# A change to a kernel

A Trainium2 kernel in Tile for eight cores. Each change is traced through the code before it is run; then its result is given, and at the end why.

## The inputs

From the reference program:

~~~python
kernel_name = 'mk_sandwich_d1_jaxref_r4_ea11cb'
~~~

The reference program's inputs, by name, type and shape, before any split over the cores:

~~~text
L0_attn_x: bfloat16 [4, 2048, 256]
L0_attn_weight_qkv: bfloat16 [256, 768]
L0_attn_out_w: bfloat16 [256, 256]
L0_attn_out_b: bfloat16 [256]
L0_ffn_W_r: bfloat16 [256, 256]
L0_ffn_W_k: bfloat16 [256, 256]
L0_ffn_W_v: bfloat16 [256, 256]
L0_ffn_mu_r: bfloat16 [256]
L0_ffn_mu_k: bfloat16 [256]
~~~

## The kernel

This version passes the check below.

~~~python
import numpy as np
import concourse.bass as bass
from concourse import mybir
from concourse.libnrt import PhysicalAddress, get_dma_mask_from_physical, logical_to_physical_core_id
F32 = mybir.dt.float32
BF16 = mybir.dt.bfloat16
I32 = mybir.dt.int32
ACT = mybir.ActivationFunctionType
ALU = mybir.AluOpType
AX = mybir.AxisListType
PE, DVE, POOL, ACTE, SP = (mybir.EngineType.PE, mybir.EngineType.DVE, mybir.EngineType.Pool,
                           mybir.EngineType.Activation, mybir.EngineType.SP)
def input_shard_spec():
    return {"L0_attn_x": (("core_a", "core_b"), "hbm", None)}
def route(arm, target):
    base = arm.logical - arm.logical % 8
    odd = arm.node_id_4 & 1
    src = logical_to_physical_core_id(arm.logical, odd, trn_type="TRN2")
    dst = logical_to_physical_core_id(base + target, odd, trn_type="TRN2")
    return PhysicalAddress.from_phys(dst).pnc, arm.pa.rid, get_dma_mask_from_physical(src, dst)
def engines(mask):
    return bin(mask).count("1")
KEYS = {
    'st16a': 58.9, 'mv16a': 47, 'st10a': 53.2, 'st12a': 61.7, 'st13a': 62.5, 'wT0a': 59, 'wT3a': -99,
    'vo6a': -129.5, 'q0a': -93.8, 'q2a': -130, 'acc1b': 24, 'acc1c': 3, 's24a': 23.5, 'acc2c': -1002.1,
    's29a': 27.5, 's30a': 12.5, 'b0a': -998.8, 'k0a': 22.5, 'k1b': 27, 'k2b': 27, 'r2b': -1004.6, 'v2a': 17.5,
    'y2a': 17.5,
}
class Plan:
    LATENCY = {(PE, PE): 0.0, (DVE, DVE): 0.127, (ACTE, ACTE): 0.153, (POOL, DVE): 0.08, (POOL, POOL): 0.1}
    def __init__(self, slots, free, keys, patience):
        self.keys, self.patience, self.counts = keys, patience, {}
        self.slots = {tag: [None] * n for tag, n in slots.items()}
        self.free = dict(free)
        self.ops, self.writers, self.users, self.tags = [], {}, {}, {}
    def given(self, t, *names):
        for name in names:
            self.writers[name] = [dict(eng=None, end=t)]
    def op(self, eng, dur, key, fn, r=(), w=(), new=None, lag=0.0, other=None):
        o = dict(ways=[(eng, dur, fn)] + ([other] if other else []), key=key, new=new, lag=lag, end=None, n=len(self.ops),
                 deps=[d for name in r for d in self.writers[name]])
        if new:
            self.tags[new[0]] = new[1]
            w = tuple(w) + (new[0],)
        for name in w:
            self.writers.setdefault(name, []).append(o)
        if w:
            name = w[0] if isinstance(w[0], str) else "%s%s" % w[0]
            self.counts[name] = self.counts.get(name, -1) + 1
            o["label"] = name + "abcdefgh"[self.counts[name]]
            o["key"] = self.keys.get(o["label"], key)
        for name in set(r) | set(w):
            if name in self.tags:
                self.users.setdefault(name, []).append(o)
        self.ops.append(o)
    def ready(self, o, eng):
        t = self.free.get(eng, 0.0)
        for d in o["deps"]:
            if d["end"] is None:
                return None
            gap = 0.0 if d["eng"] is None else self.LATENCY.get((d["eng"], eng), 0.2 if d["eng"] == PE else 0.16)
            t = max(t, d["end"] + o["lag"] + gap)
        if o["new"]:
            for d in self.users.get(self.slots[o["new"][1]][0], ()):
                if d["end"] is None:
                    return None
                t = max(t, d["end"] + (0.0 if d["eng"] == eng else 0.16))
        return t
    def emit(self):
        todo, done = self.ops, []
        self.ops = []
        while todo:
            cands = []
            for o in todo:
                ways = [(t + way[1], t, way) for way in o["ways"] for t in (self.ready(o, way[0]),) if t is not None]
                if ways:
                    cands.append(min(ways, key=lambda v: v[:2]) + (o,))
            _, first, way, f = min(cands, key=lambda c: (c[1], c[3]["key"]))
            on_pe, others, margin = self.patience[0]
            limit = first + (on_pe if way[0] == PE else others) * way[1]
            _, start, way, o = min((c for c in cands if c[2][0] == way[0] and
                                    (c[1] <= first or c[1] < limit and c[3]["key"] < f["key"] - margin)),
                                   key=lambda c: (c[3]["key"], c[3]["n"]))
            o["eng"], o["start"], o["end"], o["fn"] = way[0], start, start + way[1], way[2]
            self.free[o["eng"]] = o["end"]
            if o["new"]:
                q = self.slots[o["new"][1]]
                q.pop(0)
                q.append(o["new"][0])
            todo.remove(o)
            done.append(o)
        self.patience = self.patience[1:]
        for o in sorted(done, key=lambda o: o["start"]):
            o["fn"]()
def kernel(tc, ins, outs):
    nc = tc.nc
    x = ins["L0_attn_x"]
    out = outs[0]
    EPS = 1e-5
    ORDER = [4, 5, 6, 7, 0, 1, 2, 3]
    Q_LIMIT = 3.0
    UNIT = 2.0 ** -10
    eps_col = [207.0 / 4096.0]
    eps_col.append(round((256.0 * EPS - eps_col[0] ** 2) ** 0.5 * 2 ** 14) / 2 ** 14)
    with (
        tc.sbuf_pool(name="sb", bufs=1) as sb,
        tc.sbuf_pool(name="wk", bufs=8) as wk,
        tc.sbuf_pool(name="pp", bufs=6) as pp,
        tc.psum_pool(name="ps", bufs=2) as ps,
        tc.psum_pool(name="pm", bufs=4) as pm,
    ):
        xk_o = sb.tile([128, 2, 8, 128], BF16, name="xk_o")
        xk_p = sb.tile([128, 2, 8, 128], BF16, name="xk_p")
        v_o = sb.tile([128, 8, 258], BF16, name="v_o")
        v_p = sb.tile([128, 8, 258], BF16, name="v_p")
        bnd = sb.tile([128, 256], BF16, name="bnd")
        group = {j: 5 if j == 6 else j for j in range(8)}
        recv = {j: sb.tile([128, 8, 2 if j == 5 else 1, 256], BF16, name="recv%d" % j) for j in set(group.values())}
        y_out = {j: sb.tile([128, 2 if j == 5 else 1, 256], BF16, name="y%d" % j) for j in set(group.values())}
        x_sb = sb.tile([128, 8, 256], BF16, name="x_sb")
        wqkv = sb.tile([128, 2, 768], BF16, name="wqkv")
        wo = sb.tile([128, 2, 256], BF16, name="wo")
        wf = sb.tile([128, 3, 2, 256], BF16, name="wf")
        b_t = sb.tile([128, 2, 128], BF16, name="b_t")
        mu_bf = sb.tile([128, 2, 2], BF16, name="mu_bf")
        mu = sb.tile([128, 2, 2], F32, name="mu")
        nu = sb.tile([128, 2, 2], F32, name="nu")
        warm = sb.tile([128, 512], BF16, name="warm")
        ident = sb.tile([128, 128], BF16, name="ident")
        drop = sb.tile([128, 2, 256], BF16, name="drop")
        drop_k = sb.tile([128, 2, 256], BF16, name="drop_k")
        cent = sb.tile([128, 2, 256], BF16, name="cent")
        sign = sb.tile([128, 2], BF16, name="sign")
        mu_bc = sb.tile([128, 2, 2, 128], BF16, name="mu_bc")
        sel = sb.tile([128, 128], BF16, name="sel")
        ones = sb.tile([128, 128], BF16, name="ones")
        mhalf = sb.tile([128, 16], F32, name="mhalf")
        xn = sb.tile([128, 8, 256], BF16, name="xn")
        mv1 = sb.tile([128, 8, 2], F32, name="mv1")
        rs1 = sb.tile([128, 8], F32, name="rs1")
        wT = sb.tile([128, 4, 2, 256], BF16, name="wT")
        G = sb.tile([128, 2, 256], BF16, name="G")
        Wvo = sb.tile([128, 2, 256], BF16, name="Wvo")
        QgT = sb.tile([128, 2, 8, 128], BF16, name="QgT")
        wfT = sb.tile([128, 3, 2, 256], BF16, name="wfT")
        wmix = sb.tile([128, 2, 2, 2, 256], BF16, name="wmix")
        x1 = sb.tile([128, 8, 256], BF16, name="x1")
        xn1T = sb.tile([128, 2, 9, 128], BF16, name="xn1T")
        xr = x[0].rearrange("(p j) c -> p j c", j=8)
        wqkv_d = ins["L0_attn_weight_qkv"].rearrange("(a p) d -> p a d", p=128)
        nc.sync.dma_start(out=x_sb[:, 4:6, :], in_=xr[:, 4:6, :])
        nc.scalar.dma_start(out=wqkv[:, :, 0:512], in_=wqkv_d[:, :, 0:512])
        nc.sync.dma_start(out=x_sb[:, 6:8, :], in_=xr[:, 6:8, :])
        nc.sync.dma_start(out=x_sb[:, 0:4, :], in_=xr[:, 0:4, :])
        nc.scalar.dma_start(out=wqkv[:, :, 512:768], in_=wqkv_d[:, :, 512:768])
        nc.scalar.dma_start(out=wo[:], in_=ins["L0_attn_out_w"].rearrange("(a p) d -> p a d", p=128))
        nc.gpsimd.memset(b_t[:], 0.0)
        nc.gpsimd.memset(mhalf[:], -0.5)
        nc.gpsimd.memset(xn[:, :, 255:256], UNIT)
        nc.gpsimd.memset(v_o[:, :, 256:257], eps_col[0])
        nc.gpsimd.memset(v_o[:, :, 257:258], eps_col[1])
        with nc.allow_non_contiguous_dma(reason="small vectors, one element per partition"):
            nc.sync.dma_start(out=b_t[:, :, 127:128], in_=ins["L0_attn_out_b"].rearrange("(a p o) -> p a o", p=128, o=1))
            nc.sync.dma_start(out=mu_bf[:, 0, :], in_=ins["L0_ffn_mu_r"].rearrange("(a p) -> p a", p=128))
            nc.sync.dma_start(out=mu_bf[:, 1, :], in_=ins["L0_ffn_mu_k"].rearrange("(a p) -> p a", p=128))
        for i, n in enumerate(("L0_ffn_W_r", "L0_ffn_W_k", "L0_ffn_W_v")):
            nc.sync.dma_start(out=wf[:, i], in_=ins[n].rearrange("(a p) d -> p a d", p=128))
        pid = nc.sync.partition_id()
        manual = tc.manual_schedule(engines={PE, DVE, POOL, ACTE, SP})
        manual.__enter__()
        nc.vector.memset(warm[:], 0.0)
        nc.vector.memset(drop[:], 0.0)
        nc.vector.memset(ident[:], 0.0)
        nc.vector.memset(bnd[0:1, :], 0.0)
        nc.vector.memset(cent[:], -1.0 / 256.0)
        nc.vector.memset(ones[:], 1.0)
        nc.vector.memset(sel[:], 0.0)
        def diagonal(ap, n, fill):
            nc.gpsimd.affine_select(out=ap, in_=ap, compare_op=ALU.not_equal, fill=fill, base=0,
                                    pattern=[[-1, n]], channel_multiplier=1)
        diagonal(drop[:, 0, 0:128], 128, 1.0)
        diagonal(drop[:, 1, 128:255], 127, 1.0)
        nc.gpsimd.affine_select(out=drop[:, 1, 0:255], in_=drop[:, 1, 0:255], compare_op=ALU.not_equal, fill=-1.0,
                                base=-127, pattern=[[0, 255]], channel_multiplier=1)
        diagonal(ident[:], 128, 1.0)
        nc.vector.tensor_copy(out=drop_k[:], in_=drop[:])
        nc.vector.memset(drop_k[:, :, 255:256], 1.0 / 16.0)
        def last_row(ap, fill):
            nc.gpsimd.affine_select(out=ap, in_=ap, compare_op=ALU.not_equal, fill=fill, base=-127, pattern=[[0, 1]],
                                    channel_multiplier=1)
        last_row(drop_k[:, 1, 255:256], -255.0 / 16.0)
        nc.gpsimd.memset(sign[:], 1.0)
        last_row(sign[:, 1:2], -1.0 + 2.0 ** -8)
        wps = pm.tile([128, 512], F32, name="warm_ps", tag="m")
        for _ in range(6):
            nc.tensor.matmul(wps[:], lhsT=warm[:, 0:128], rhs=warm[:], start=True, stop=True)
        cc_ctx = tc.collective(replica_groups=[list(range(8))],
                               shared_outs=[xk_p[:], v_p[:], bnd[0:1, :]] + [r[:] for r in recv.values()], sems=10)
        cc = cc_ctx.__enter__()
        s_xk, s_v, s_bnd, *s_out = cc.sems
        def pow_half(dst, var, n):
            nc.gpsimd.tensor_tensor(out=dst, in0=var, in1=mhalf[:, :n], op=ALU.pow)
        plan = Plan({"s": 2, "acc": 2, "m": 4}, {PE: 3.3, DVE: 2.3, ACTE: 3.6, POOL: 3.7},
                    KEYS, [(0.3, 0.0, 0.4), (0.3, 0.0, 5.0)])
        op = plan.op
        T = {}
        for t, names in ((2.38, ("x4", "x5")), (3.32, ("w0", "w1")), (3.65, ("x6", "x7")), (4.1, ("w2",)),
                         (4.86, ("x0", "x1", "x2", "x3")), (5.3, ("w3",)), (5.5, ("b_t",)), (7.0, ("wf",))):
            plan.given(t, *names)
        def psum(name, shape, dtype=F32):
            T[name] = (pm if plan.tags[name] == "m" else ps).tile(shape, dtype, name=name[0] + "_ps", tag=plan.tags[name])
            return T[name]
        def chain(dst, terms, start=True, stop=True):
            for i, (l, r) in enumerate(terms):
                nc.tensor.matmul(dst, lhsT=l, rhs=r, start=(start and i == 0), stop=(stop and i == len(terms) - 1))
        def keys(g, k):
            return (xk_o, v_o, (4, 0)[g] + k) if g < 2 else (xk_p, v_p, (4, 0)[g - 2] + k)
        def scores(i, t, g):
            for k in range(4):
                xk, _, kt = keys(g, k)
                chain(T["s", i][:, k, :], [(xk[:, c, kt, :], QgT[:, c, t, :]) for c in range(2)])
        def qk(i, t, g):
            psum(("s", i), [128, 4, 128])
            scores(i, t, g)
        def evacuate(key, dst, name, scale=1.0, eng=None, w=(), dve_time=0.598):
            def on_act():
                nc.scalar.activation(out=dst, in_=T[name][:], func=ACT.Copy, scale=scale)
            def on_dve():
                nc.vector.tensor_scalar(dst, T[name][:], scale, None, ALU.mult)
            act, dve = (ACTE, 0.478, on_act), (DVE, dve_time, on_dve)
            op(*(dve if eng == DVE else act)[:2], key, (dve if eng == DVE else act)[2], r=[name], w=w,
               other=dve if eng is None else None)
        def stats1(p0, key):
            def bn(p):
                T["st1", p] = wk.tile([128, 6], F32, name="st1")
                nc.vector.bn_stats(out=T["st1", p][:], in_=x_sb[:, p, :])
            def ve():
                T["ve1", p0] = wk.tile([128, 2], F32, name="ve1")
                nc.vector.tensor_scalar(T["ve1", p0][:], mv1[:, p0:p0 + 2, 1], EPS, None, ALU.add)
            for p in (p0, p0 + 1):
                op(DVE, 0.335, key, lambda p=p: bn(p), r=["x%d" % p], w=[("st1", p)])
            for p in (p0, p0 + 1):
                op(DVE, 0.075, key - 30, lambda p=p: nc.vector.bn_aggr(out=mv1[:, p, :], in_=T["st1", p][:]), r=[("st1", p)],
                   w=[("mv1", p0)])
            op(DVE, 0.07, key - 30, ve, r=[("mv1", p0)], w=[("ve1", p0)])
            op(POOL, 0.664, key, lambda: pow_half(rs1[:, p0:p0 + 2], T["ve1", p0][:], 2), r=[("ve1", p0)], w=[("rs1", p0)])
            for p in (p0, p0 + 1):
                op(DVE, 0.256, key, lambda p=p: nc.vector.tensor_scalar(xn[:, p, 0:255], x_sb[:, p, 0:255], mv1[:, p, 0:1],
                                                                        rs1[:, p:p + 1], ALU.subtract, ALU.mult),
                   r=[("rs1", p0)], w=[("xn", p0)])
        def xT(p0, key):
            def transposes():
                pt = psum(("xt", p0), [128, 2, 2, 128], BF16)
                for p in range(2):
                    for c in range(2):
                        nc.tensor.transpose(out=pt[:, c, p, :], in_=xn[:, p0 + p, c * 128:(c + 1) * 128], identity=ident[:])
            op(PE, 0.264, key, transposes, r=[("xn", p0)], new=(("xt", p0), "m"))
            evacuate(key, xk_o[:, :, p0:p0 + 2, :], ("xt", p0), w=[("xk", p0), "xk"], dve_time=0.331)
        def weight_T(i, src, rhs, tag, key, r):
            def mm():
                pt = psum(("wT", i), [128, 2, 256])
                for k in range(2):
                    chain(pt[:, k, :], [(src[:, a, k * 128:(k + 1) * 128], rhs[:, a, :]) for a in range(2)])
            op(PE, (0.85, 0.85, 0.43, 0.43)[i], key, mm, r=r, new=(("wT", i), tag))
            evacuate(key, wT[:, i], ("wT", i), eng=ACTE if i < 2 else None, w=[("w", i)])
        def contract_d(dst, name, i0, i1, scale, bias, key, r=()):
            def mm():
                pt = psum((name, 0), [128, 2, 256])
                for a in range(2):
                    chain(pt[:, a, :], [(wT[:, i0, d, a * 128:(a + 1) * 128], wT[:, i1, d, :]) for d in range(2)],
                          stop=not (bias and a == 1))
                if bias:
                    chain(pt[:, 1, :], [(b_t[:, e, :], cent[:, e, :]) for e in range(2)], start=False)
            op(PE, 0.43 + 0.27 * bias, key, mm, r=[("w", i0), ("w", i1)] + list(r), new=((name, 0), "m"))
            evacuate(key, dst[:], (name, 0), scale, w=[name])
        def qg(p0, key):
            def mm():
                qp = psum(("q", p0), [128, 2, 2, 128])
                for c2 in range(2):
                    chain(qp[:, c2], [(G[:, c1, c2 * 128:(c2 + 1) * 128], xk_o[:, c1, p0:p0 + 2, :]) for c1 in range(2)])
            op(PE, 0.524, key, mm, r=[("xk", p0), "G"], new=(("q", p0), "m"))
            evacuate(key, QgT[:, :, p0:p0 + 2, :], ("q", p0), w=[("Q", p0)])
        def guard(p0, key, eng, e, dur):
            def square():
                T["sq1", p0] = wk.tile([128, 2, 2, 128], BF16, name="q_sq")
                eng.tensor_tensor(out=T["sq1", p0][:], in0=QgT[:, :, p0:p0 + 2, :], in1=QgT[:, :, p0:p0 + 2, :], op=ALU.mult)
            def norm():
                n_ps = psum(("n", 0), [128, 8]) if first else T["n", 0]
                for t in range(2):
                    chain(n_ps[:, p0 + t:p0 + t + 1], [(T["sq1", p0][:, c, t, :], sign[:, c:c + 1]) for c in range(2)])
            first = p0 == 4
            op(e, dur, key, square, r=[("Q", p0)], w=[("sq1", p0)])
            if first:
                op(PE, 0.09, key, norm, r=[("sq1", p0)], new=(("n", 0), "acc"))
            else:
                op(PE, 0.09, key, norm, r=[("sq1", p0), ("n", 0)], w=[("n", 0)])
        def vproj(p0, tag, key, eng=None):
            def mm():
                vp = psum(("vo", p0), [128, 2, 256])
                for p in range(2):
                    chain(vp[:, p, :], [(xk_o[:, c, p0 + p, :], Wvo[:, c, :]) for c in range(2)])
            op(PE, 0.524, key, mm, r=[("xk", p0), "Wvo"], new=(("vo", p0), tag))
            evacuate(key, v_o[:, p0:p0 + 2, 0:256], ("vo", p0), eng=eng, w=["v"])
        def exchange(dst, src, sem):
            for arm in tc.SwitchCoreId([POOL], n=512):
                pnc, rid, mask = route(arm, arm.logical % 8 ^ 1)
                cc.remote_dma(dst, src, remote_sem=sem, pid=pnc, routing_id=rid, dma_engine_mask=mask)
                cc.wait_inc(sem, engines(mask), acquire=[dst])
        def wf_T(i):
            def mm():
                pt = psum(("wf", i), [128, 2, 256], BF16)
                for a in range(2):
                    for k in range(2):
                        nc.tensor.transpose(out=pt[:, k, a * 128:(a + 1) * 128], in_=wf[:, i, a, k * 128:(k + 1) * 128],
                                            identity=ident[:])
            op(PE, 0.264, 1.5 + i, mm, r=["wf"], new=(("wf", i), "m"))
            evacuate(1.5 + i, wfT[:, i], ("wf", i), w=["wfT%d" % i], dve_time=0.331)
        def centre():
            for a in range(2):
                diagonal(cent[:, a, a * 128:(a + 1) * 128], 128, 255.0 / 256.0)
        def scale_bias():
            nc.gpsimd.tensor_scalar(b_t[:, :, 127], b_t[:, :, 127], 1.0 / UNIT, 0.0, ALU.mult, ALU.add)
        def worst():
            T["n_max"] = sb.tile([128, 1], F32, name="n_max")
            nc.vector.tensor_reduce(out=T["n_max"][:], in_=T["n", 0][:], axis=AX.X, op=ALU.max)
        def compare():
            T["over"] = sb.tile([128, 1], BF16, name="over")
            nc.vector.tensor_scalar(T["over"][:], T["n_max"][:], Q_LIMIT, None, ALU.is_gt)
        def count():
            chain(psum(("o", 0), [128, 1])[0:1, :], [(T["over"][:], ones[:, 0:1])])
        flag = sb.tile([1, 1], I32, name="flag")
        op(POOL, 0.48, -98, centre, w=["cent"])
        op(POOL, 0.16, -90, scale_bias, r=["b_t"], w=["b_t"])
        for i, p0 in enumerate((4, 6, 0, 2)):
            stats1(p0, -100 + i)
            xT(p0, -50 + i)
        weight_T(0, wqkv[:, :, 0:256], drop, "s", -60, ["w0"])
        weight_T(1, wqkv[:, :, 256:512], drop_k, "s", -60, ["w1"])
        contract_d(G, "G", 0, 1, 1.0 / 16.0, False, -55)
        weight_T(2, wqkv[:, :, 512:768], drop, "acc", 45, ["w2"])
        weight_T(3, wo, cent, "acc", 46, ["w3", "cent"])
        contract_d(Wvo, "Wvo", 2, 3, 1.0, True, 47, r=["b_t"])
        for i, p0 in enumerate((4, 6, 0, 2)):
            qg(p0, -45 + i)
            guard(p0, i, nc.vector, DVE, 0.335)
            vproj(p0, "m", 60 + i)
        op(POOL, 0.4, -50, lambda: exchange(xk_p[:], xk_o[:], s_xk), r=["xk"])
        op(POOL, 0.4, 9, lambda: exchange(v_p[:], v_o[:], s_v), r=["v"])
        op(DVE, 0.075, -40, worst, r=[("n", 0)], w=["n_max"])
        op(DVE, 0.07, -40, compare, r=["n_max"], w=["over"])
        op(PE, 0.05, -40, count, r=["over"], new=(("o", 0), "acc"))
        op(DVE, 0.065, -40, lambda: nc.vector.tensor_copy(out=flag[:], in_=T["o", 0][0:1, :]), r=[("o", 0)], w=["flag"])
        for i in range(2):
            op(PE, 0.53, 70 + i, lambda i=i: qk(i, 4, i), r=["xk", ("Q", 4)], new=(("s", i), "s"))
        plan.emit()
        taken = max(plan.writers["flag"][-1]["end"] + 0.82, plan.free[PE] + 0.3)
        plan.free.update({e: max(plan.free[e], taken + (0.15 if e == ACTE else 0.0)) for e in (PE, DVE, ACTE)})
        unsafe = nc.values_load(flag[0:1, 0:1], engines=[PE, DVE], min_val=0, max_val=128,
                                skip_runtime_bounds_check_because="a count of at most 128 partitions")
        with tc.If(unsafe > 0):
            for t in range(8):
                mx = wk.tile([128, 4], F32, name="mx")
                for g in range(4):
                    s_ps = ps.tile([128, 4, 128], F32, name="f_ps", tag="acc")
                    xk = (xk_o, xk_p)[g // 2]
                    for c in range(2):
                        nc.tensor.matmul(s_ps[:], lhsT=QgT[:, c, t, :], rhs=xk[:, c, 4 * (g % 2):4 * (g % 2) + 4, :],
                                         start=(c == 0), stop=(c == 1))
                    nc.vector.tensor_reduce(out=mx[:, g:g + 1], in_=s_ps[:], axis=AX.XY, op=ALU.max)
                m1 = wk.tile([128, 1], F32, name="m1")
                nc.vector.tensor_reduce(out=m1[:], in_=mx[:], axis=AX.X, op=ALU.max)
                nc.vector.tensor_scalar(sel[:, 127:128], m1[:], -1.0 / UNIT, None, ALU.mult)
                m_ps = ps.tile([128, 128], F32, name="m_ps", tag="acc")
                nc.tensor.matmul(m_ps[:], lhsT=sel[:], rhs=ident[:], start=True, stop=True)
                nc.vector.tensor_tensor(out=QgT[:, 1, t, :], in0=QgT[:, 1, t, :], in1=m_ps[:], op=ALU.add)
            for i in range(2):
                scores(i, 4, i)
        of = out.rearrange("b s c -> (b s) c").rearrange("(r p j) c -> p r j c", r=8, p=128, j=8)
        LAST, FOLDED, LATE = -1000.0, (1, 2), 80.0
        def small(name):
            T[name] = wk.tile([128, 1], F32, name=name[0])
            return T[name]
        def work(name, shape):
            T[name] = wk.tile(shape, BF16, name=name[0])
            return T[name]
        def attention(i, t, g):
            def exp():
                T["p", i] = pp.tile([128, 4, 128], BF16, name="pT")
                nc.scalar.activation(out=T["p", i][:], in_=T["s", i][:], func=ACT.Exp)
            def pv():
                acc = psum(("acc", t), [128, 512]) if g == 0 else T["acc", t]
                for k in range(4):
                    _, v, kt = keys(g, k)
                    nc.tensor.matmul(acc[:, 0:258], lhsT=T["p", i][:, k, :], rhs=v[:, kt, 0:258],
                                     start=(g == 0 and k == 0), stop=(g == 3 and k == 3))
            if i > 1:
                op(PE, 0.53, i - 2.1, lambda: qk(i, t, g), new=(("s", i), "s"))
            op(ACTE, 0.478, i, exp, r=[("s", i)], w=[("p", i)])
            if g == 0:
                op(PE, 0.53, i, pv, r=[("p", i)], new=(("acc", t), "acc"))
            else:
                op(PE, 0.53, i, pv, r=[("p", i), ("acc", t)], w=[("acc", t)])
        def exchange_boundary():
            xn1 = T["xn1", 7]
            for arm in tc.SwitchCoreId([POOL], n=512):
                rank = arm.logical % 8
                if rank % 2 == 0:
                    pnc, rid, mask = route(arm, rank ^ 1)
                    cc.remote_dma(bnd[0:1, :], xn1[127:128, :], remote_sem=s_bnd, pid=pnc, routing_id=rid,
                                  dma_engine_mask=1)
                else:
                    cc.wait_inc(s_bnd, 1, acquire=[bnd[0:1, :]])
        def send(j0, n, sem, key):
            def transfer():
                for arm in tc.SwitchCoreId([POOL], n=512):
                    rank = arm.logical % 8
                    if rank:
                        pnc, rid, mask = route(arm, 0)
                        cc.remote_dma(recv[j0][:, rank], y_out[j0][:], remote_sem=sem, pid=pnc,
                                      routing_id=rid, dma_engine_mask=mask)
                    else:
                        base = arm.logical - rank
                        odd = arm.node_id_4 & 1
                        ph = [logical_to_physical_core_id(base + r, odd, trn_type="TRN2") for r in range(8)]
                        total = sum(engines(get_dma_mask_from_physical(ph[r], ph[0])) for r in range(1, 8))
                        cc.wait_inc(sem, total, acquire=[recv[j0][:]])
            def own():
                queue.dma_start(out=of[:, 0, j0:j0 + n, :], in_=y_out[j0][:])
            def others():
                nc.sync.dma_start(out=of[:, 1:8, j0:j0 + n, :], in_=recv[j0][:, 1:8], cond=(pid == 0))
            ys = [("y", j) for j in range(j0, j0 + n)]
            op(POOL, 0.4, key, transfer, r=ys, w=[("sent", j0)])
            queue = nc.scalar if j0 in (2, 3, 4) else nc.sync
            op(ACTE if j0 in (2, 3, 4) else SP, 0.1 if j0 in (2, 3, 4) else 0.4, LATE if j0 in (2, 3, 4) else 0, own, r=ys)
            op(SP, 0.4, 0, others, r=[("sent", j0)], w=[("stored", j0)], lag=2.6)
        def post(t, e):
            last = t == 3
            k = LAST if last else e
            def acc():
                return T["acc", t][:, 0:256]
            op(ACTE, 0.357, k, lambda: nc.scalar.activation(out=work(("sq", t), [128, 258])[:], in_=T["acc", t][:, 0:258],
                                                            func=ACT.Square, scale=1.0 / 16.0, accum_out=small(("v2", t))[:]),
               r=[("acc", t)], w=[("v2", t)])
            op(POOL, 0.505, k, lambda: pow_half(small(("rs", t))[:], T["v2", t][:], 1), r=[("v2", t)], w=[("rs", t)])
            if last:
                def covariance():
                    nc.vector.scalar_tensor_tensor(out=work(("xu", t), [128, 256])[:], in0=T["xc", t][:], scalar=1.0,
                                                   in1=acc(), op0=ALU.mult, op1=ALU.mult, accum_out=small(("c2", t))[:])
                op(DVE, 0.256, 3, lambda: nc.vector.tensor_scalar(work(("xc", t), [128, 256])[:], x_sb[:, t, :], mv1[:, t, 0:1],
                                                                  2.0 / 256.0, ALU.subtract, ALU.mult), w=[("xc", t)])
                op(DVE, 0.07, 3, lambda: nc.vector.tensor_scalar(small(("vx", t))[:], mv1[:, t, 1:2], 1.0 + EPS, None, ALU.add),
                   w=[("vx", t)])
                op(DVE, 0.335, k, covariance, r=[("v2", t), ("acc", t), ("xc", t)], w=[("c2", t)])
                op(DVE, 0.13, k + 1, lambda: nc.vector.tensor_scalar(small(("el", t))[:], T["acc", t][:, 256:257],
                                                                 T["acc", t][:, 256:257], -EPS / eps_col[0] ** 2, ALU.mult,
                                                                 ALU.mult), r=[("v2", t), ("acc", t)], w=[("el", t)])
                op(DVE, 0.13, k, lambda: nc.vector.scalar_tensor_tensor(out=small(("q", t))[:], in0=T["rs", t][:],
                                                                        scalar=T["el", t][:], in1=T["c2", t][:],
                                                                        op0=ALU.mult, op1=ALU.add),
                   r=[("rs", t), ("el", t), ("c2", t)], w=[("q", t)])
                op(DVE, 0.13, k, lambda: nc.vector.scalar_tensor_tensor(out=small(("ve", t))[:], in0=T["q", t][:],
                                                                        scalar=T["rs", t][:], in1=T["vx", t][:],
                                                                        op0=ALU.mult, op1=ALU.add),
                   r=[("rs", t), ("q", t), ("vx", t)], w=[("ve", t)])
            op(DVE, 0.396, k + 40 * last, lambda: nc.vector.scalar_tensor_tensor(out=x1[:, t, :], in0=acc(), scalar=T["rs", t][:],
                                                                     in1=x_sb[:, t, :], op0=ALU.mult, op1=ALU.add),
               r=[("acc", t), ("rs", t)], w=[("x1", t)])
            if not last:
                statistics("a", t, k, lambda: x1[:, t, :], ("x1", t), EPS)
            op(POOL, 0.505, k, lambda: pow_half(small(("rs3", t))[:], T["ve", t][:], 1), r=[("ve", t)], w=[("rs3", t)])
            op(DVE, 0.256, k, lambda: nc.vector.tensor_scalar(work(("xn1", t), [128, 256])[:], x1[:, t, :],
                                                              mv1[:, t, 0:1] if last else T["mva", t][:, 0:1],
                                                              T["rs3", t][:], ALU.subtract, ALU.mult),
               r=[("x1", t), ("rs3", t)], w=[("xn1", t)])
            if t == 7:
                op(POOL, 0.4, k, exchange_boundary, r=[("xn1", t)], w=["bnd"])
            def transposes():
                pt = psum(("xT", t), [128, 2, 128], BF16)
                for c in range(2):
                    nc.tensor.transpose(out=pt[:, c, :], in_=T["xn1", t][:, c * 128:(c + 1) * 128], identity=ident[:])
            op(PE, 0.132, k, transposes, r=[("xn1", t)], new=(("xT", t), "m"))
            op(ACTE, 0.264, k, lambda: nc.scalar.copy(out=xn1T[:, :, t + 1, :], in_=T["xT", t][:]),
               r=[("xT", t)], w=[("xn1T", t + 1)],
               other=(DVE, 0.2, lambda: nc.vector.tensor_copy(out=xn1T[:, :, t + 1, :], in_=T["xT", t][:])) if t < 4 else None)
            if t == 7:
                op(ACTE, 0.264, k + 2, lambda: nc.scalar.copy(out=xn1T[:, :, 0, 1:128], in_=T["xT", t][:, :, 0:127]),
                   r=[("xT", t)], w=[("xn1T", 0)])
        def statistics(tag, t, k, src, name, eps):
            def aggr():
                T["mv" + tag, t] = wk.tile([128, 2], F32, name="mv" + tag)
                nc.vector.bn_aggr(out=T["mv" + tag, t][:], in_=T["st" + tag, t][:])
            def stats():
                T["st" + tag, t] = wk.tile([128, 6], F32, name="st" + tag)
                nc.vector.bn_stats(out=T["st" + tag, t][:], in_=src())
            ve = "ve" if tag == "a" else "vf"
            op(DVE, 0.335, k, stats, r=[name], w=[("st" + tag, t)])
            op(DVE, 0.075, min(k, LAST + 1) if t < 5 else k, aggr, r=[("st" + tag, t)], w=[("mv" + tag, t)])
            op(DVE, 0.07, min(k, LAST + 1) if t < 5 else k, lambda: nc.vector.tensor_scalar(small((ve, t))[:], T["mv" + tag, t][:, 1:2], eps, None, ALU.add),
               r=[("mv" + tag, t)], w=[(ve, t)])
        def boundary_column():
            def column():
                bp = psum(("b", 0), [128, 2])
                for c in range(2):
                    nc.tensor.matmul(bp[:, c:c + 1], lhsT=bnd[0:1, c * 128:(c + 1) * 128], rhs=ones[0:1, 0:1],
                                     start=True, stop=True)
            op(PE, 0.13, 25, column, r=["bnd"], new=(("b", 0), "m"), lag=4.0)
            op(ACTE, 0.06, 25, lambda: nc.scalar.copy(out=xn1T[:, :, 0, 0:1], in_=T["b", 0][:].unsqueeze(2)),
               r=[("b", 0)], w=[("xn1T", 0)])
        def gate(t, k):
            last = t in (3, 4)
            def v():
                vp = psum(("v", t), [128, 256])
                chain(vp[:], [(T["ka", t][:, c, :], wfT[:, 2, c, :]) for c in range(2)])
            op(PE, 0.263, k, v, r=[("ka", t), "wfT2"], new=(("v", t), "m"))
            op(DVE, 0.335, k, lambda: nc.vector.scalar_tensor_tensor(out=work(("z", t), [128, 256])[:], in0=T["th", t][:],
                                                                     scalar=1.0, in1=T["v", t][:], op0=ALU.add, op1=ALU.mult),
               r=[("th", t), ("v", t)], w=[("z", t)])
            statistics("f", t, k, lambda: T["z", t][:], ("z", t), 4 * EPS)
            op(POOL, 0.505, k, lambda: pow_half(small(("rs4", t))[:], T["vf", t][:], 1), r=[("vf", t)], w=[("rs4", t)])
            if last:
                op(DVE, 0.196, k + 10, lambda: nc.vector.tensor_scalar(work(("zc", t), [128, 256])[:], T["z", t][:],
                                                                       T["mvf", t][:, 0:1], None, ALU.subtract),
                   r=[("z", t), ("mvf", t)], w=[("zc", t)])
                op(DVE, 0.396, k, lambda: nc.vector.scalar_tensor_tensor(out=y_out[group[t]][:, t - group[t], :], in0=T["zc", t][:],
                                                                         scalar=T["rs4", t][:], in1=x1[:, t, :],
                                                                         op0=ALU.mult, op1=ALU.add),
                   r=[("zc", t), ("rs4", t), ("x1", t)], w=[("y", t)])
                return
            if t < 3:
                k = LAST + (45, 2, 3)[t]
            def normalized(eng):
                return lambda: eng.tensor_scalar(work(("yn", t), [128, 256])[:], T["z", t][:], T["mvf", t][:, 0:1],
                                                 T["rs4", t][:], ALU.subtract, ALU.mult)
            op(DVE, 0.256, k, normalized(nc.vector), r=[("z", t), ("rs4", t)], w=[("yn", t)])
            def residual(eng):
                return lambda: eng.tensor_tensor(out=y_out[group[t]][:, t - group[t], :], in0=T["yn", t][:], in1=x1[:, t, :], op=ALU.add)
            if t < 3:
                op(DVE, 0.202, k, residual(nc.vector), r=[("yn", t), ("x1", t)], w=[("y", t)],
                   other=(POOL, 0.623, residual(nc.gpsimd)))
            else:
                op(POOL, 0.623, k, residual(nc.gpsimd), r=[("yn", t), ("x1", t)], w=[("y", t)])
        def relu_square(t, k):
            def relu(eng):
                dst, src = work(("kr", t), [128, 2, 128]), T["k", t]
                if eng == DVE:
                    nc.vector.tensor_scalar(dst[:], src[:], 0.0, None, ALU.max)
                else:
                    nc.scalar.activation(out=dst[:], in_=src[:], func=ACT.Relu)
            def square(eng):
                dst, src = work(("ka", t), [128, 2, 128]), T["kr", t]
                if eng == DVE:
                    nc.vector.tensor_tensor(out=dst[:], in0=src[:], in1=src[:], op=ALU.mult)
                else:
                    nc.scalar.activation(out=dst[:], in_=src[:], func=ACT.Square)
            either = t in (1, 2, 3, 4)
            op(ACTE, 0.264, k, lambda: relu(ACTE), r=[("k", t)], w=[("kr", t)],
               other=(DVE, 0.331, lambda: relu(DVE)) if either else None)
            op(ACTE, 0.307, k, lambda: square(ACTE), r=[("kr", t)], w=[("ka", t)],
               other=(DVE, 0.202, lambda: square(DVE)) if either else None)
        def tanh(t, k, src=None):
            op(ACTE, 0.264, k, lambda: nc.scalar.activation(out=work(("th", t), [128, 256])[:], in_=T["r", t][:], func=ACT.Tanh,
                                                            scale=0.5), r=[src or ("r", t)], w=[("th", t)])
        def ffn(t, k):
            xp, xc = xn1T[:, :, t, :], xn1T[:, :, t + 1, :]
            xs = [("xn1T", t), ("xn1T", t + 1)]
            def both(ap):
                return ap.unsqueeze(1).to_broadcast([128, 2, 2, 128])
            if t in FOLDED:
                def kmm(w):
                    kp = psum(("k", t), [128, 2, 128]) if w else T["k", t]
                    for e in range(2):
                        chain(kp[:, e, :], [(wmix[:, 1, w, c, e * 128:(e + 1) * 128], (xc, xp)[w][:, c, :]) for c in range(2)],
                              start=(w == 1 and e == 0), stop=(w == 0 and e == 1))
                def rmm(w):
                    rp = psum(("r", t), [128, 256]) if w else T["r", t]
                    chain(rp[:], [((xc, xp)[w][:, c, :], wmix[:, 0, w, c, :]) for c in range(2)], start=w == 1, stop=w == 0)
                op(PE, 0.263, k - 2, lambda: kmm(1), r=[xs[0], "wmix1"], new=(("k", t), "m"))
                op(PE, 0.263, k - 2, lambda: rmm(1), r=[xs[0], "wmix0"], new=(("r", t), "m"))
                op(PE, 0.263, k, lambda: kmm(0), r=[xs[1], ("k", t)], w=[("k", t)])
                op(PE, 0.263, k, lambda: rmm(0), r=[xs[1], ("r", t)], w=[("r", t)])
            else:
                op(DVE, 0.202, k, lambda: nc.vector.tensor_tensor(out=work(("d", t), [128, 2, 128])[:], in0=xc, in1=xp,
                                                                  op=ALU.subtract), r=xs, w=[("d", t)])
                op(DVE, 0.335, k, lambda: nc.vector.tensor_tensor(out=work(("part", t), [128, 2, 2, 128])[:],
                                                                  in0=both(T["d", t][:]), in1=mu_bc[:], op=ALU.mult),
                   r=[("d", t), "mu_bc"], w=[("part", t)])
                op(DVE, 0.335, k, lambda: nc.vector.tensor_tensor(out=work(("mix", t), [128, 2, 2, 128])[:],
                                                                  in0=T["part", t][:], in1=both(xp), op=ALU.add),
                   r=[("part", t)] + xs, w=[("mix", t)])
                def kmm():
                    kp = psum(("k", t), [128, 2, 128])
                    for e in range(2):
                        chain(kp[:, e, :], [(wfT[:, 1, c, e * 128:(e + 1) * 128], T["mix", t][:, 1, c, :]) for c in range(2)])
                def rmm():
                    chain(psum(("r", t), [128, 256])[:], [(T["mix", t][:, 0, c, :], wfT[:, 0, c, :]) for c in range(2)])
                op(PE, 0.263, k, kmm, r=[("mix", t), "wfT1"], new=(("k", t), "m"))
                op(PE, 0.263, k, rmm, r=[("mix", t), "wfT0"], new=(("r", t), "m"))
            relu_square(t, k)
            tanh(t, k)
            gate(t, k)
        def last_ffn():
            xs = {j: xn1T[:, :, j + 1, :] for j in (2, 3, 4)}
            early = {3: (2, 1), 4: (4, 0)}
            late = {3: (3, 0), 4: (3, 1)}
            def k_part(t, half, first):
                kp = psum(("k", t), [128, 2, 128]) if first else T["k", t]
                j, w = half[t]
                for e in range(2):
                    chain(kp[:, e, :], [(wmix[:, 1, w, c, e * 128:(e + 1) * 128], xs[j][:, c, :]) for c in range(2)],
                          start=(first and e == 0), stop=(not first and e == 1))
            def r_part(t, half, first):
                if first and t == 4:
                    psum(("r", 43), [128, 2, 256])
                T["r", t] = rp = T["r", 43][:, 4 - t, :]
                j, w = half[t]
                chain(rp, [(xs[j][:, c, :], wmix[:, 0, w, c, :]) for c in range(2)],
                      start=(first and t == 4), stop=(not first and t == 3))
            for t, k in ((4, 35), (3, 37)):
                op(PE, 0.263, k, lambda t=t: k_part(t, early, True), r=[("xn1T", early[t][0] + 1), "wmix1"], new=(("k", t), "s"))
            op(PE, 0.263, 37, lambda: r_part(4, early, True), r=[("xn1T", 5), "wmix0"], new=(("r", 43), "acc"))
            op(PE, 0.263, 37, lambda: r_part(3, early, True), r=[("xn1T", 3), ("r", 43)], w=[("r", 43)])
            for t in (4, 3):
                op(PE, 0.263, LAST, lambda t=t: k_part(t, late, False), r=[("xn1T", 4), ("k", t)], w=[("k", t)])
            for t in (4, 3):
                op(PE, 0.263, LAST + 1, lambda t=t: r_part(t, late, False), r=[("xn1T", 4), ("r", 43)], w=[("r", 43)])
            relu_square(4, LAST)
            relu_square(3, LAST)
            for t in (4, 3):
                tanh(t, LAST + 1, ("r", 43))
            gate(4, LAST)
            gate(3, LAST + 1)
        def prepare_ffn():
            for i in range(3):
                wf_T(i)
            op(POOL, 0.1, 0, lambda: nc.gpsimd.tensor_copy(out=mu[:], in_=mu_bf[:]), w=["mu"])
            op(POOL, 0.1, 0, lambda: nc.gpsimd.tensor_scalar(nu[:], mu[:], -1.0, 1.0, ALU.mult, ALU.add), r=["mu"], w=["nu"])
            op(POOL, 0.6, 0, lambda: nc.gpsimd.tensor_copy(out=mu_bc[:], in_=mu_bf[:].unsqueeze(3).to_broadcast([128, 2, 2, 128])),
               w=["mu_bc"])
            for m in range(2):
                for w, f in ((0, mu), (1, nu)):
                    for c in range(2):
                        op(POOL, 0.5, 3 + 4 * c, lambda m=m, w=w, f=f, c=c: nc.gpsimd.tensor_scalar(
                            wmix[:, m, w, c, :], wfT[:, m, c, :], f[:, m, c:c + 1], 0.0, ALU.mult, ALU.add),
                           r=["mu", "nu", "wfT%d" % m], w=["wmix%d" % m])
        steps = [(4, 0), (4, 1), (5, 0), (5, 1), (4, 2), (4, 3), (5, 2), (5, 3)]
        steps += [(t, g) for t in ORDER[2:] for g in range(4)]
        prepare_ffn()
        for i, (t, g) in enumerate(steps):
            attention(i, t, g)
        end = {t: steps.index((t, 3)) for t in ORDER}
        for t in ORDER:
            post(t, end[t])
            if t == 7:
                boundary_column()
        sends = {6: (5, 2), 7: (7, 1), 0: (0, 1), 1: (1, 1), 2: (2, 1)}
        for i, t in enumerate((5, 6, 7, 0, 1, 2)):
            k = end[t] + 2 if t > 4 else {0: 26, 1: 34, 2: 36}[t]
            ffn(t, k)
            if t in sends:
                send(*sends[t], s_out[i - 1], k)
        last_ffn()
        send(4, 1, s_out[5], LAST + 2)
        send(3, 1, s_out[6], LAST + 2)
        plan.emit()
        manual.__exit__(None, None, None)
        cc_ctx.__exit__(None, None, None)
~~~

## The check

Each version is built for the chip and then run in the instruction-level simulator with its race detector on. The run must end, and the outputs must be finite and agree with the reference within bounds. A version can fail by a data race, a semaphore race, a deadlock, NaN or inf, wrong values, a read of memory that it has not written, or a refusal by the build. The simulator fills memory that was never written with NaN and refuses most reads of bytes that still belong to an earlier tile. Tile gives a tile its slot at its first write; tiles of one tag take their slots in the order in which the code first writes them, while other ready work may be reordered; a deadlock over slots is found when the kernel is built.

## Change 1, to the kernel above

~~~diff
--- before.py
+++ after.py
@@ -195,9 +195,9 @@
         for _ in range(6):
             nc.tensor.matmul(wps[:], lhsT=warm[:, 0:128], rhs=warm[:], start=True, stop=True)
         cc_ctx = tc.collective(replica_groups=[list(range(8))],
-                               shared_outs=[xk_p[:], v_p[:], bnd[0:1, :]] + [r[:] for r in recv.values()], sems=10)
+                               shared_outs=[xk_p[:], v_p[:], bnd[0:1, :]] + [r[:] for r in recv.values()], sems=11)
         cc = cc_ctx.__enter__()
-        s_xk, s_v, s_bnd, *s_out = cc.sems
+        s_xk, s_v, s_bnd, s_done, *s_out = cc.sems
         def pow_half(dst, var, n):
             nc.gpsimd.tensor_tensor(out=dst, in0=var, in1=mhalf[:, :n], op=ALU.pow)
         plan = Plan({"s": 2, "acc": 2, "m": 4}, {PE: 3.3, DVE: 2.3, ACTE: 3.6, POOL: 3.7},
@@ -410,6 +410,7 @@
                                   dma_engine_mask=1)
                 else:
                     cc.wait_inc(s_bnd, 1, acquire=[bnd[0:1, :]])
+        issued = {}
         def send(j0, n, sem, key):
             def transfer():
                 for arm in tc.SwitchCoreId([POOL], n=512):
@@ -417,7 +418,11 @@
                     if rank:
                         pnc, rid, mask = route(arm, 0)
                         cc.remote_dma(recv[j0][:, rank], y_out[j0][:], remote_sem=sem, pid=pnc,
-                                      routing_id=rid, dma_engine_mask=mask)
+                                      routing_id=rid, dma_engine_mask=mask, local_sem=s_done)
+                        issued[rank] = issued.get(rank, 0) + engines(mask)
+                        if j0 == 3:
+                            cc.wait_inc(s_done, issued[rank], acquire_for_writing=[y[:] for y in y_out.values()],
+                                        block_collective=True)
                     else:
                         base = arm.logical - rank
                         odd = arm.node_id_4 & 1
~~~

### Trace

1. The diff, in order.
 - `sems=10` becomes `sems=11`, and `s_done` is taken as the fourth name of `cc.sems`, ahead of `*s_out`.
 - A Python dict `issued = {}` is made once, before `send`.
 - In the `if rank:` arm of `transfer`, `remote_dma` gains `local_sem=s_done`; `issued[rank]` grows by `engines(mask)`; when `j0 == 3` a `cc.wait_inc(s_done, issued[rank], acquire_for_writing=[...], block_collective=True)` follows. It touches all seven `y_out` tiles.

2. Semaphore count. Does `s_out` still hold enough? Before: 10 - 3 = 7. After: 11 - 4 = 7. The users are `s_out[i - 1]` for i = 1..5, giving indices 0..4, then `s_out[5]` and `s_out[6]`. Seven sends, seven semaphores, so the unpacking is sound.

3. The sends. `sends` covers 6: (5,2), 7: (7,1), 0: (0,1), 1: (1,1), 2: (2,1); then `send(4, ...)` and `send(3, ...)`. That is seven remote DMAs per sending core, all from POOL, all now counting on `s_done`. The dict `y_out` has keys `set(group.values())` = {0,1,2,3,4,5,7}, and each of these is sent once. Every name in the new call exists.

4. Does sharing one semaphore among seven DMAs let the wait pass early? The Trainium skill warns that a partial count on a shared semaphore does not say which DMA landed. A wait for the sum over all of them is free of that, provided the sum is right and the j0 = 3 send is issued last. Both points need the actual numbers.

5. Order of issue. `transfer` runs when `emit` calls `o["fn"]()` sorted by planned start. `send(3)` reads `("y", 3)`, which comes from `gate(3, LAST + 1)`, after the late halves that read `("xn1T", 4)`; t = 3 is last in `ORDER`. `send(4)` depends on the same late xn1T tile but through `gate(4, LAST)`. `send(2)` needs only tokens 1 and 2, though its key is 36. An early j0 = 3 is not the expected order, but the planner's times are not worked out here. The sum deserves the closer look.

6. Run the sum by hand. The loop is `for arm in tc.SwitchCoreId([POOL], n=512)`, a Python loop that builds one arm per logical core. `rank = arm.logical % 8`, while `base = arm.logical - rank` and `arm.node_id_4` show that `arm.logical` ranges beyond 7. So one rank is met in 512 / 8 = 64 arms of a single `transfer`: rank 1 at logical 1, 9, 17, ..., 505.

7. `issued` is keyed by `rank`, not by `arm.logical`, and the addition runs at build time in every arm. Let e be the engine count of rank 1, taken equal in all arms for the sketch.
 - First send: after logical 1 the entry is e, after logical 9 it is 2e, after logical 505 it is 64e.
 - Middle, after the fourth send: 256e.
 - After six sends: 384e.
 - Seventh send (j0 = 3, if last): logical 1 adds e and emits a wait for 385e; logical 9 emits 386e; logical 505 emits 448e.

8. What increments arrive? A core executes only its own arm of each switch, so its seven DMAs give 7e if each engine adds one, as the paired `wait_inc(sem, engines(mask))` in `exchange` counts on the remote side. 385e against 7e: the wait cannot be met. Could the planner's order rescue it? Were j0 = 3 issued third, the wait would still be 129e or more against at most 7e. No order of sends helps.

9. Rank 0 takes the `else` arm, where `total` is recomputed locally in each arm, so nothing accumulates there. Its waits on `s_out` are unaffected, since the senders issue their last DMA before their new wait. Cores 1 to 7 stop on POOL at `s_done`.

10. Could the build object to the large value first? The limit of a wait count is in no printed line; the Trainium skill does not say. The implementation of `SwitchCoreId` is left out too; the argument rests on `n=512` and on the arithmetic with `base`.

11. Weighing. Semaphore unpacking and operands close. The accumulated count is wrong in every arm and on every schedule, about 55 times too high or more. A hang on seven cores is the forecast; a refusal over the wait value is the lesser alternative, and a semaphore race would need a satisfiable wait.

Verdict before the run: it deadlocks (chance of passing: 10 in 100).

### Result

The version deadlocked.

~~~text
concourse.bass_interp.DeadlockException: Deadlock detected!
 Core 3 deadlocked waiting for Sem97 (barrier_Pool_Activation_PE_DVE_SP_release), sem=0 is_ge 1 in instruction I-18654
 Core 3 deadlocked waiting for Sem97 (barrier_Pool_Activation_PE_DVE_SP_release), sem=0 is_ge 1 in instruction I-18656
~~~

## Trying a fix

Step 7 found it: `issued` is keyed by `rank`, so 64 arms share an entry. Core 3, halted on Sem97 at sem=0 is_ge 1 in I-18654, likely awaits an engine stopped by the `s_done` wait. The repair needs one total per arm, hence the key `arm.logical`.

~~~diff
--- before.py
+++ after.py
@@ -420,7 +420,7 @@
                         cc.remote_dma(recv[j0][:, rank], y_out[j0][:], remote_sem=sem, pid=pnc,
                                       routing_id=rid, dma_engine_mask=mask, local_sem=s_done)
-                        issued[rank] = issued.get(rank, 0) + engines(mask)
+                        issued[arm.logical] = issued.get(arm.logical, 0) + engines(mask)
                         if j0 == 3:
-                            cc.wait_inc(s_done, issued[rank], acquire_for_writing=[y[:] for y in y_out.values()],
+                            cc.wait_inc(s_done, issued[arm.logical], acquire_for_writing=[y[:] for y in y_out.values()],
                                         block_collective=True)
                     else:
~~~

Each arm now adds its own mask once per send, so the wait asks for seven times its engine count, which its seven DMAs supply. Two risks stay: `local_sem` may gain another count per DMA than `engines(mask)`, and the planner may place another send after j0 = 3, leaving increments uncounted. The existing remote counts and the keys of sends 4 and 3 make both less likely than a pass. Chance of passing: 77 in 100.

The patched version deadlocked.

~~~text
concourse.bass_interp.DeadlockException: Deadlock detected!
 Core 4 deadlocked waiting for Sem97 (barrier_Pool_Activation_PE_DVE_SP_release), sem=0 is_ge 1 in instruction I-18609
 Core 4 deadlocked waiting for Sem97 (barrier_Pool_Activation_PE_DVE_SP_release), sem=0 is_ge 1 in instruction I-18611
~~~

### A second try, on top of the first

The first try fell short: `sem=0 is_ge 1` on Sem97 returns, now on core 4 in I-18609 and I-18611. Its key assumed that `arm.logical` is unique. `route` passes `arm.logical` and the parity of `arm.node_id_4` separately, so `logical` likely numbers cores within a node. With 512 arms over four nodes each key would recur four times per switch: six sends leave 24e, and the seventh asks for 25e to 28e against 7e, which likely stops Pool. The build-time accumulation across arms, set off by the `issued` line, is the fault. A repair can count switches, not arm visits: `route(arm, 0)` gives one arm the same mask every time, so mask engines times distinct `j0` suffices. Waiting once all `y_out` groups are recorded also makes the total complete in any order.

~~~diff
--- before.py
+++ after.py
@@ -420,7 +420,7 @@
                         cc.remote_dma(recv[j0][:, rank], y_out[j0][:], remote_sem=sem, pid=pnc,
                                       routing_id=rid, dma_engine_mask=mask, local_sem=s_done)
-                        issued[arm.logical] = issued.get(arm.logical, 0) + engines(mask)
-                        if j0 == 3:
-                            cc.wait_inc(s_done, issued[arm.logical], acquire_for_writing=[y[:] for y in y_out.values()],
+                        issued[j0] = True
+                        if len(issued) == len(y_out):
+                            cc.wait_inc(s_done, engines(mask) * len(issued), acquire_for_writing=[y[:] for y in y_out.values()],
                                         block_collective=True)
                     else:
~~~

However many arms share a logical number, the wait is now seven times the arm's own engine count, and it is placed in the switch of the last send, after every increment it counts has been issued. The main remaining risk is that `local_sem` gains fewer counts per DMA than the mask has engines, which would deadlock again; more counts could race. The repeated-key reading explains both runs and weighs more. Chance of passing: 72 in 100.

The patched version passed the check.

The pass confirms that a reachable total ends the hang; the patched version was not run on a chip. It cures the fault and keeps `local_sem` and the blocking wait. The first try's "seven times its engine count" was false: its run hung, so keys by `arm.logical` were shared too. Four arms per key stays a guess at left-out lines. The new `len(issued)` condition was not tested alone.

## Why change 1 failed

`cc.wait_inc(s_done, ...)` is a real Pool wait because of `block_collective=True`; a bare one would itself hold no engine. The messages name only a barrier on cores 3 and 4, so that Pool stopped at `s_done` is inferred from the code and from the pass of the last patch.

The deciding rule comes from the code and the two runs: a count summed over several build-time arms that share a key is not a count one core receives, whether `rank` or `arm.logical` keys the sum. The total that one core receives is its own mask's engine count times the sends it has made. The starting kernel had neither `local_sem` nor this wait.

A chip would hang as well (not run): no engine supplies the missing increments, and the Trainium skill's hang page lists unsatisfiable semaphore waits as a usual cause.

The trace in hindsight. The forecast was right, and steps 7 and 8 decided it; 64, 384e, 385e and 448e recount correctly under step 7's assumptions. Step 6's list of logical numbers up to 505 likely does not hold, since the first try's run shows that `arm.logical` recurs.

Step 8's "No order of sends helps" is false: were j0 = 3 sent first, the first arm of each rank would wait for just e, which its own DMA brings. Step 11's "on every schedule, about 55 times too high or more" falls with it: 385/7 is 55 only with j0 = 3 last, and sent third the value is 129e against the 3e sent by then, 43 times, because the blocking wait holds the later sends.

Step 5's doubt about the order stays open: the patched version waits in whichever send comes last. Its pass fits step 8's one increment per engine: fewer would have left the wait for 7e short. On step 10, the build accepted the value.

To carry over. When a wait total is accumulated in Python inside a `SwitchCoreId` loop, check how many arms share the dictionary key, and compare the total with the increments that a single core's own arms produce.
